# A change to a kernel

A Trainium2 kernel in raw Bass. Each change is traced through the code before it is run; then its result is given, and at the end why.

## The inputs

From the reference program:

~~~python
kernel_name = 'mk_adj_ffn_d1_adj_r2_6966b3'
~~~

The reference program's inputs, by name, type and shape:

~~~text
x: float32 [32, 256, 256]
adj: float32 [32, 256, 256]
L0_gnn_W1: float32 [256, 256]
L0_gnn_b1: float32 [256]
L0_gnn_W2: float32 [256, 256]
L0_gnn_b2: float32 [256]
L0_gnn_W3: float32 [256, 256]
L0_gnn_b3: float32 [256]
L0_ffn_W_hash: float32 [4, 256]
L0_ffn_W1: float32 [64, 256, 1024]
L0_ffn_b1: float32 [64, 1024]
L0_ffn_W2: float32 [64, 1024, 256]
L0_ffn_b2: float32 [64, 256]
~~~

## The kernel

This version passes the check below. Parts that the changes do not touch are left out, as marked.

~~~python
import concourse.bass as bass
from concourse import mybir
from contextlib import ExitStack
def gnn_then_hash_routed_experts(
    nc: bass.Bass,
    x: bass.AP,
    adj: bass.AP,
    gw1: bass.AP,
    gb1: bass.AP,
    gw2: bass.AP,
    gb2: bass.AP,
    gw3: bass.AP,
    gb3: bass.AP,
    w_hash: bass.AP,
    ew1: bass.AP,
    eb1: bass.AP,
    ew2: bass.AP,
    eb2: bass.AP,
    out: bass.AP,
):
    fp32 = mybir.dt.float32
    fp32r = mybir.dt.float32r
    bf16 = mybir.dt.bfloat16
    i32 = mybir.dt.int32
    ALU = mybir.AluOpType
    ACT = mybir.ActivationFunctionType
    AX = mybir.AxisListType
    P = 128
    B, N, D = x.shape
    E, _, F = ew1.shape
    K = 2
    T = B * N
    CAP = -(-(T * K * 5) // (E * 4))
    EPS = 1e-5
    BUCKET_SCALE = 8.0
    PAIRS = B // 2
    TPP = 2 * N // P
    KD = D // P
    NT = T // P
    JF = F // P
    WIDTHS = [128, 192, 256, CAP]
    PLAIN = 192
    HIDDEN_RING = 4
    FILL = P
    STRIDE = CAP + FILL
    CB = -(-CAP // P)
    SPARE = CB * P
    ROW = D + 4
    ID, WEIGHT = D, D + 1
    DROPPED = float(1 << 20)
    U = 4
    HALF = E // 2
    SENT = 16 * CB
    def blocks(w):
        return [(c, min(P, w - c * P)) for c in range(-(-w // P))]
    rows_hbm = nc.dram_tensor("expert_rows", (E * STRIDE, ROW), fp32, kind="Internal").ap()
# ... lines 57 to 59 left out
    with ctx:
        def sb(name, shape, dt=fp32):
            return ctx.enter_context(nc.sbuf_tensor(name, shape, dt))
        def sem(name):
            return ctx.enter_context(nc.semaphore(name))
# ... lines 65 to 69 left out
        with ExitStack() as first:
            def sb1(name, shape, dt=fp32):
                return first.enter_context(nc.sbuf_tensor(name, shape, dt))
# ... lines 73 to 143 left out
        ps = ctx.enter_context(nc.psum_tensor("ps", [P, 8, 512], fp32))
        T_BANK, Y_BANK, H1_BANK, S2_BANK, H2_BANK, S3_BANK, O3_BANK = 0, 1, 2, 3, 0, 1, 2
        PREFIX = ps[:, 3, 0:TPP * E]
        COUNTS = ps[:, 7, 0:E]
        XT_BANKS, H_BANK, H_BANKS, Y_BANK2 = ps[:, 0:2, :], 2, 4, 6
        def bank(b, g):
            return ps[:, 4 * g + b, :].rearrange("p (k n) -> p k n", k=2)
        def y_bank(c, m):
            return ps[0:m, Y_BANK2 + c // 2, (c % 2) * D:(c % 2) * D + D]
        S = {n: sem(n) for n in """
            adj_loaded x_loaded consts_in eb1_loaded consts_made
            adj_t_ps y_ps h1_ps s2_ps h2_ps s3_ps o3_ps
            gw1_hi gw1_lo adj_hi adj_lo y_lo s2_lo s3_lo adj_t_sb y_sb h1_sb s2_sb h2_sb s3_sb x1_made
            xn_made xb3_made scale_step shift_step scale_made scale2_made var_made newton_step cnt_made prefix_ps prefix_read run_made
            slots_made rows_made rows_copied x1_stored spare_zeroed rows_known y_bias total_ps count_made b1_ps b1_sb dve_step pool_step
# ... lines 159 to 167 left out
        N_CONSTS = 8
        block = ctx.enter_context(nc.Block())
        def expert(j, u):
            return 2 * j + u // 2 + HALF * (u % 2)
        def later(j, u, d):
            return j + (u + d) // U, (u + d) % U
        def uses(j, u):
            return 2 * j + u // 2 + 1
        def rounds_sent(eng, j, u, d):
            at, place = later(j, u, d)
            eng.wait_ge(y_sent[place], SENT * (at + 1))
        def counts_of(eng, which, j, ahead):
            n = U + (0 if is_last(j, E // U) else ahead)
            return nc.values_load_multi_w_load_instructions(
                count[0:1, bass.ds(U * j, n)], engines=(which,), min_val=0, max_val=CAP)[1]
        def by_width(eng, n, body):
            with eng.If(n < WIDTHS[0] + 1):
                body(WIDTHS[0])
            with eng.Else():
                with eng.If(n < WIDTHS[2] + 1):
                    with eng.If(n < WIDTHS[1] + 1):
                        body(WIDTHS[1])
                    with eng.Else():
                        body(WIDTHS[2])
                with eng.Else():
                    body(WIDTHS[3])
        def rounds(eng, body):
            body(0)
            with eng.Fori(1, E // U - 1) as j:
                body(j)
            body(E // U - 1)
        def pairs(eng, body):
            body(0)
            with eng.Fori(1, PAIRS - 1) as i:
                body(i)
            body(PAIRS - 1)
        def passed(eng):
            eng.sem_inc(S["passed"], 1)
        def is_first(i):
            return isinstance(i, int) and i == 0
        def is_last(i, n):
            return isinstance(i, int) and i == n - 1
        @block.sync
        def _(sp):
            def load_x(i):
                sp.dma_start(x_in[:, :, :], x_tok[bass.ds(i * 2 * N, 2 * N), :].rearrange(
                    "(t p) d -> p t d", p=P)).then_inc(S["x_loaded"], 16)
            def load_adj(i):
                sp.dma_start(adj_in[:, :, :], adj_tok[bass.ds(i * 2 * N, 2 * N), :].rearrange(
                    "(t p) d -> p t d", p=P)).then_inc(S["adj_loaded"], 16)
            def store_x1(i):
                sp.wait_ge(S["x1_made"], 2 * i + 2)
                sp.dma_start(out[bass.ds(i * 2 * N, 2 * N), :].rearrange("(t p) d -> p t d", p=P),
                             x1[:, :, :]).then_inc(S["x1_stored"], 16)
            def load_w1(j, u):
                sp.dma_start(w1_sb[:, u, :, :], ew1[expert(j, u)].rearrange(
                    "(k p) f -> p k f", p=P)).then_inc(w1_loaded[u], 16)
            def load_w2(j, u, h):
                sp.dma_start(w2_half[:, h, :, :], ew2[expert(j, u), h * F // 2:(h + 1) * F // 2, :].rearrange(
                    "(f p) d -> p f d", p=P)).then_inc(w2_loaded[h], 16)
            def load_b2(j, u):
                sp.dma_start(eb2_bc[:, u % 2, :], eb2[expert(j, u), :].partition_broadcast(
                    P)).then_inc(b2_loaded[u % 2], 16)
# ... lines 231 to 239 left out
            for k in range(K):
                sp.dma_start(hash_bc[:, k, :], w_hash[k, :].partition_broadcast(P)).then_inc(S["consts_in"], 16)
            sp.dma_start(eb1_in, eb1).then_inc(S["eb1_loaded"], 16)
            sp.wait_ge(S["consts_made"], 1)
# ... lines 244 to 249 left out
            load_b2(0, 0)
            with sp.Fori(1, PAIRS) as i:
                sp.wait_ge(S["adj_t_ps"], 2 * i)
                load_adj(i)
# ... lines 254 to 256 left out
                store_x1(i - 1)
            store_x1(PAIRS - 1)
            def fill(j, u, n):
                sp.dma_start(rows_hbm[bass.ds(expert(j, u) * STRIDE + n, FILL), :],
                             empty_row[:, :]).then_inc(filled[u], 16)
            def load_rows(j, u, n):
# ... lines 263 to 265 left out
                def body(w):
                    full, rest = w // P, w % P
                    if full:
                        sp.dma_start(xr[:, u, 0:full, :], rows_hbm[bass.ds(row, full * P), :].rearrange(
                            "(c p) d -> p c d", p=P)).then_inc(xr_loaded[u], 16 if rest else 32)
                    if rest:
                        sp.dma_start(xr[0:rest, u, full, :], rows_hbm[bass.ds(
                            row + full * P, rest), :]).then_inc(xr_loaded[u], 16 if full else 32)
                by_width(sp, n, body)
            sp.wait_ge(S["count_made"], 1)
# ... lines 276 to 285 left out
            def round_of_loads(j):
                n = first_counts if is_first(j) else counts_of(sp, mybir.EngineType.SP, j, U)
                for u in range(U):
                    i = U * j + u
                    if not (is_last(j, E // U) and u == 3):
                        for h in range(2):
                            sp.wait_ge(w2_lo[h], i + 1)
# ... lines 293 to 295 left out
                        load_b2(*later(j, u, 1))
                    if not is_last(j, E // U):
                        fill(*later(j, u, U), n[u + U])
                    if not (is_last(j, E // U) and u >= 1):
                        if not (is_first(j) and u == 0):
                            sp.wait_ge(S["hid_ps"], JF * i)
# ... lines 302 to 307 left out
            for u in range(U):
                sp.wait_ge(y_sent[u], SENT * (E // U))
        @block.gpsimd
        def _(pool):
            nc.gpsimd.memset(xr[:, :, :, :], 0.0)
            nc.gpsimd.memset(ones_f[:, :], 1.0)
            nc.gpsimd.memset(ones_b[:, :], 1.0)
            nc.gpsimd.memset(run_cnt[:, :], 0.0)
            nc.gpsimd.memset(minus_half[:, :], -0.5)
            nc.gpsimd.memset(payload[:, :, :, :], 1.0 / K)
            nc.gpsimd.memset(empty_row[:, :], 0.0).then_inc(S["pool_step"], 1)
            pool.wait_ge(S["pool_step"], 1)
            nc.gpsimd.memset(empty_row[:, ID:ID + 1], float(T))
            nc.gpsimd.affine_select(out=ident[:, :], in_=ones_f[:, :], compare_op=ALU.is_equal, fill=0.0, base=0,
                                    pattern=[[-1, P]], channel_multiplier=1)
            nc.gpsimd.affine_select(out=before[:, :], in_=ones_b[:, :], compare_op=ALU.is_gt, fill=0.0, base=0,
                                    pattern=[[1, P]], channel_multiplier=-1)
            nc.gpsimd.iota(expert_no[:, :], pattern=[[1, E]], base=0, channel_multiplier=0,
                           allow_small_or_imprecise_dtypes=True)
            nc.gpsimd.iota(spare_no[:, :], pattern=[[P, CB]], base=0, channel_multiplier=1,
                           allow_small_or_imprecise_dtypes=True)
            nc.gpsimd.iota(token_no[:, :, :], pattern=[[TPP * P, PAIRS], [P, TPP]], base=0, channel_multiplier=1,
                           allow_small_or_imprecise_dtypes=True).then_inc(S["consts_made"], 1)
            pool.wait_ge(S["consts_in"], 16 * N_CONSTS)
            def add_b3(i):
                pool.wait_ge(S["x_loaded"], 16 * (i + 1))
                if not is_first(i):
                    pool.wait_ge(S["x1_made"], 2 * i)
                nc.gpsimd.tensor_tensor(xb3[:, :, :], x_in[:, :, :],
                                        gb3_bc[:, :].unsqueeze(1).to_broadcast([P, TPP, D]),
                                        ALU.add).then_inc(S["xb3_made"], 1)
            def count_pair(i):
                pool.wait_ge(S["prefix_ps"], i + 1)
                nc.gpsimd.tensor_tensor(two_cnt[:, :, :], tile_cnt[:, 0:2, :], tile_cnt[:, 2:4, :],
                                        ALU.add).then_inc(S["pool_step"], 1)
                pool.wait_ge(S["pool_step"], 2 * i + 2)
                nc.gpsimd.tensor_tensor(run_cnt[:, :], run_cnt[:, :], two_cnt[:, 0, :], ALU.add).then_inc(S["pool_step"], 1)
                pool.wait_ge(S["pool_step"], 2 * i + 3)
                nc.gpsimd.tensor_tensor(run_cnt[:, :], run_cnt[:, :], two_cnt[:, 1, :], ALU.add).then_inc(S["run_made"], 1)
                pool.wait_ge(S["run_made"], i + 1)
            def send_rows(i, k):
                if k == 1:
                    pool.wait_ge(S["rows_copied"], i + 1)
                pool.wait_ge(S["slots_made"], i + 1)
                passed(pool)
                for t in range(TPP):
                    c = k * TPP + t
                    nc.gpsimd.indirect_dma_start(
                        out=rows_hbm, out_offset=bass.IndirectOffsetOnAxis(ap=slot[:, c:c + 1], axis=0),
                        in_=payload[:, k, t, :], in_offset=None, bounds_check=E * STRIDE - 1,
                        oob_is_err=False).then_inc(rows_sent[k], 16)
            def scales(which, n):
                r = rstd[:, which, :, :]
                at = 4 * (n - 1)
                def step(ins, k):
                    ins.then_inc(S["newton_step"], 1)
                    pool.wait_ge(S["newton_step"], at + k)
                pool.wait_ge(S["var_made"], n)
                step(nc.gpsimd.tensor_tensor(r[:, 0, :], var_e[:, which, :], minus_half[:, :], ALU.pow), 1)
                step(nc.gpsimd.tensor_tensor(r[:, 1, :], r[:, 0, :], r[:, 0, :], ALU.mult), 2)
                step(nc.gpsimd.tensor_tensor(r[:, 2, :], r[:, 1, :], var_e[:, which, :], ALU.mult), 3)
                passed(pool)
                step(nc.gpsimd.tensor_scalar(r[:, 1, :], r[:, 2, :], -0.5, 1.5, ALU.mult, ALU.add), 4)
                return nc.gpsimd.tensor_tensor(r[:, 3, :], r[:, 0, :], r[:, 1, :], ALU.mult)
            def first_scales(i, n):
                scales(0, n).then_inc(S["scale_step"], 1)
                pool.wait_ge(S["scale_step"], i + 1)
                nc.gpsimd.tensor_tensor(shift[:, :], mv[:, 0, :, 0], rstd[:, 0, 3, :],
                                        ALU.mult).then_inc(S["shift_step"], 1)
                pool.wait_ge(S["shift_step"], i + 1)
                passed(pool)
                nc.gpsimd.tensor_scalar(shift[:, :], shift[:, :], -1.0, None, ALU.mult).then_inc(S["scale_made"], 1)
            def second_scales(n):
                scales(1, n).then_inc(S["scale2_made"], 1)
            first_scales(0, 1)
            def pair_of_graphs(i):
                if not is_first(i):
                    second_scales(2 * i + 1)
                add_b3(i)
                if not is_first(i) and not (isinstance(i, int) and i == 1):
                    send_rows(i - 2, 1)
                if not is_last(i, PAIRS):
                    first_scales(i + 1, 2 * i + 2)
                if not is_first(i):
                    count_pair(i - 1)
                    send_rows(i - 1, 0)
            for i in range(2):
                pair_of_graphs(i)
            with pool.Fori(2, PAIRS - 1) as i:
                pair_of_graphs(i)
            pair_of_graphs(PAIRS - 1)
            second_scales(2 * PAIRS)
            send_rows(PAIRS - 2, 1)
            def w1_lo_parts(j, u):
                for q in range(4):
                    pool.wait_ge(S["w1_hi"], 2 * (U * j + u) + q // 2 + 1)
                    cols = slice(q * F // 4, (q + 1) * F // 4)
                    nc.gpsimd.tensor_tensor(w1_lo[:, u % 2, :, cols], w1_sb[:, u, :, cols],
                                            w1_hi[:, u % 2, :, cols].bitcast(fp32), ALU.subtract).then_inc(S["w1_lo"], 1)
            def w2_lo_half(j, u):
                pool.wait_ge(S["w2_hi"], 2 * (U * j + u) + 2)
                nc.gpsimd.tensor_tensor(w2_low[:, u % 2, JF // 2:, :], w2_half[:, 1, :, :],
                                        w2_hi[:, u % 2, JF // 2:, :].bitcast(fp32), ALU.subtract).then_inc(w2_lo[1], 1)
            w1_lo_parts(0, 0)
            w2_lo_half(0, 0)
            count_pair(PAIRS - 1)
            for k in range(K):
                send_rows(PAIRS - 1, k)
            pool.wait_ge(S["x1_stored"], 16 * PAIRS)
            pool.wait_ge(S["spare_zeroed"], 16)
            pool.wait_ge(S["count_made"], 1)
            passed(pool)
            def send_results(j, u, n):
                def body(w):
                    if not (is_first(j) and u == 0):
                        rounds_sent(pool, j, u, -1)
                    pool.wait_ge(S["y_made"], U * j + u + 1)
                    passed(pool)
                    cs = blocks(w)
                    for c, m in cs:
                        nc.gpsimd.indirect_dma_start(
                            out=out, out_offset=bass.IndirectOffsetOnAxis(ap=row_i[0:m, u, c:c + 1], axis=0),
                            in_=y_out[0:m, u % 2, c, :], in_offset=None, bounds_check=T + SPARE - 1,
                            compute_op=ALU.add).then_inc(y_sent[u], SENT - 16 * (len(cs) - 1) if c == 0 else 16)
                by_width(pool, n, body)
            def w1_lo_where_split(j, u, n):
                with pool.If(n > PLAIN):
                    w1_lo_parts(j, u)
                with pool.Else():
                    pool.wait_ge(S["w1_hi"], 2 * (U * j + u) + 2)
                    passed(pool)
                    for q in range(4):
                        pool.drain().then_inc(S["w1_lo"], 1)
            first_counts = counts_of(pool, mybir.EngineType.Pool, 0, 2)
            w1_lo_where_split(0, 1, first_counts[1])
            def round_of_sends(j):
                n = first_counts if is_first(j) else counts_of(pool, mybir.EngineType.Pool, j, 2)
                for u in range(U):
                    if not (is_last(j, E // U) and u == 3):
                        w2_lo_half(*later(j, u, 1))
                    if not (is_last(j, E // U) and u >= 2):
                        w1_lo_where_split(*later(j, u, 2), n[u + 2])
                    send_results(j, u, n[u])
            rounds(pool, round_of_sends)
        @block.scalar
        def _(act):
            act.wait_ge(S["consts_in"], 16 * N_CONSTS)
            def out_of_psum(to, frm, ready, done, g_no):
                act.wait_ge(ready, g_no + 1)
                nc.scalar.copy(to, frm).then_inc(done, 1)
            def relu_out(to, g, b, bias, ready, done, g_no):
                act.wait_ge(ready, g_no + 1)
                for hb in range(KD):
                    last = nc.scalar.activation(to[:, g, hb, :], bank(b, g)[:, hb, :], ACT.Relu,
                                                bias=bias[:, hb:hb + 1])
                last.then_inc(done, 1)
# ... lines 464 to 466 left out
            def normalise(i, ts):
                if ts[0] == 0:
                    act.wait_ge(S["scale_made"], i + 1)
                for t in ts:
                    last = nc.scalar.activation(xn[:, t, :], x_in[:, t, :], ACT.Identity,
                                                scale=rstd[:, 0, 3, t:t + 1], bias=shift[:, t:t + 1])
                last.then_inc(S["xn_made"], 1)
            normalise(0, (0, 1))
            normalise(0, (2, 3))
            def copy_rows(i):
                act.wait_ge(S["rows_made"], i + 1)
                if not is_first(i):
                    act.wait_ge(rows_sent[1], 16 * TPP * i)
                nc.scalar.copy(payload[:, 1, :, 0:D], payload[:, 0, :, 0:D]).then_inc(S["rows_copied"], 1)
            def adjacencies_out(i):
                for g in range(2):
                    out_of_psum(adj_t[:, g, :, :], bank(T_BANK, g), S["adj_t_ps"], S["adj_t_sb"], 2 * i + g)
            adjacencies_out(0)
            def pair_of_graphs(i):
                for g in range(2):
                    if not is_first(i):
                        act.wait_ge(S["o3_ps"], 2 * (i - 1) + g + 1)
                    out_of_psum(adj_hi[:, g, :, :], bank(T_BANK, g), S["adj_t_ps"], S["adj_hi"], 2 * i + g)
                for g in range(2):
                    out_of_psum(y_hi[:, g, :, :], bank(Y_BANK, g), S["y_ps"], S["y_sb"], 2 * i + g)
                for g in range(2):
                    relu_out(h1_t, g, H1_BANK, gb1_sb, S["h1_ps"], S["h1_sb"], 2 * i + g)
                for g in range(2):
                    out_of_psum(s2_hi[:, g, :, :], bank(S2_BANK, g), S["s2_ps"], S["s2_sb"], 2 * i + g)
                for g in range(2):
                    relu_out(h2_t, g, H2_BANK, gb2_sb, S["h2_ps"], S["h2_sb"], 2 * i + g)
                if not is_first(i):
                    copy_rows(i - 1)
                for g in range(2):
                    out_of_psum(s3_hi[:, g, :, :], bank(S3_BANK, g), S["s3_ps"], S["s3_sb"], 2 * i + g)
                    if not is_last(i, PAIRS):
                        normalise(i + 1, (2 * g, 2 * g + 1))
                if not is_last(i, PAIRS):
                    adjacencies_out(i + 1)
            pairs(act, pair_of_graphs)
            def w2_hi_parts(j, u):
                i = U * j + u
                if not (is_first(j) and u < 2):
                    act.wait_ge(S["down_done"], i - 1)
                for h in range(2):
                    act.wait_ge(w2_loaded[h], 16 * (i + 1))
                    nc.scalar.copy(w2_hi[:, u % 2, h * JF // 2:(h + 1) * JF // 2, :],
                                   w2_half[:, h, :, :]).then_inc(S["w2_hi"], 1)
# ... lines 515 to 518 left out
            w2_hi_parts(0, 0)
            copy_rows(PAIRS - 1)
            act.wait_ge(S["count_made"], 1)
            act.wait_ge(S["b1_sb"], 1)
            passed(act)
            def round_of_gelus(j):
                n = counts_of(act, mybir.EngineType.Activation, j, 0)
                for u in range(U):
                    i = U * j + u
                    bias = bass.ds(expert(j, u), 1)
                    def body(w):
# ... lines 530 to 542 left out
                        if not (is_first(j) and u == 0):
                            act.wait_ge(S["y_made"], i)
                        for c, m in blocks(P if w <= P else CAP):
                            last = nc.scalar.activation(y_bias[0:m, c, :], eb2_bc[0:m, u % 2, :], ACT.Copy,
                                                        scale=xr[0:m, u, c, WEIGHT:WEIGHT + 1])
                        last.then_inc(S["y_bias"], 1)
                    by_width(act, n[u], body)
                    if not (is_last(j, E // U) and u == 3):
                        w2_hi_parts(*later(j, u, 1))
            rounds(act, round_of_gelus)
        @block.vector
        def _(dve):
            PER_PAIR = 2 + 4 + 12
            made = {"base": 0, "n": 0}
            def step(ins):
                made["n"] += 1
                ins.then_inc(S["dve_step"], 1)
                dve.wait_ge(S["dve_step"], made["base"] + made["n"])
            def variances(which, src):
                for t in range(TPP):
                    last = nc.vector.bn_stats(stats[:, t, :], src(t))
                step(last)
                passed(dve)
                for t in range(TPP):
                    last = nc.vector.bn_aggr(mv[:, which, t, :], stats[:, t, :])
                step(last)
                nc.vector.tensor_scalar(var_e[:, which, :], mv[:, which, :, 1], EPS, None,
                                        ALU.add).then_inc(S["var_made"], 1)
            def lo_part(lo, frm, hi, hi_made, made_now, i, g):
                dve.wait_ge(S[hi_made], 2 * i + g + 1)
                nc.vector.tensor_tensor(lo[:, g, :, :], frm, hi[:, g, :, :].bitcast(fp32),
                                        ALU.subtract).then_inc(S[made_now], 1)
            def adj_and_y_lo(i):
                for g in range(2):
                    lo_part(y_lo, bank(Y_BANK, g), y_hi, "y_sb", "y_lo", i, g)
                    lo_part(adj_lo, adj_t[:, g, :, :], adj_hi, "adj_hi", "adj_lo", i, g)
            def s2_lo_of(i, g):
                lo_part(s2_lo, bank(S2_BANK, g), s2_hi, "s2_sb", "s2_lo", i, g)
            def s3_lo_of(i, g):
                lo_part(s3_lo, bank(S3_BANK, g), s3_hi, "s3_sb", "s3_lo", i, g)
            def first_variances(i):
                dve.wait_ge(S["x_loaded"], 16 * (i + 1))
                if not is_first(i):
                    dve.wait_ge(S["xn_made"], 2 * i)
                variances(0, lambda t: x_in[:, t, :])
            def residual(i):
                dve.wait_ge(S["xb3_made"], i + 1)
                if not is_first(i):
                    dve.wait_ge(S["x1_stored"], 16 * i)
                for g in range(2):
                    dve.wait_ge(S["o3_ps"], 2 * i + g + 1)
                    nc.vector.tensor_tensor(x1[:, 2 * g:2 * g + 2, :], bank(O3_BANK, g),
                                            xb3[:, 2 * g:2 * g + 2, :], ALU.add).then_inc(S["x1_made"], 1)
                dve.wait_ge(S["x1_made"], 2 * i + 2)
                passed(dve)
            def second_norm(i):
                variances(1, lambda t: x1[:, t, :])
                if not is_last(i, PAIRS):
                    adj_and_y_lo(i + 1)
                dve.wait_ge(S["scale2_made"], i + 1)
                if not is_first(i):
                    dve.wait_ge(rows_sent[0], 16 * TPP * i)
                for t in range(TPP):
                    last = nc.vector.tensor_scalar(payload[:, 0, t, 0:D], x1[:, t, :], mv[:, 1, t, 0:1],
                                                   rstd[:, 1, 3, t:t + 1], ALU.subtract, ALU.mult)
                last.then_inc(S["rows_made"], 1)
                dve.wait_ge(S["rows_made"], i + 1)
                for k in range(K):
                    if k == 1 and not is_last(i, PAIRS):
                        s2_lo_of(i + 1, 0)
                        if not is_last(i, PAIRS - 1):
                            first_variances(i + 2)
                        s2_lo_of(i + 1, 1)
                    for t in range(TPP):
                        c = k * TPP + t
                        last = nc.vector.tensor_tensor_reduce(
                            out=prod[:, c, :], in0=payload[:, 0, t, 0:D], in1=hash_bc[:, k, :], scale=1.0,
                            scalar=0.0, op0=ALU.mult, op1=ALU.add, accum_out=score[:, c:c + 1])
                step(last)
                step(nc.vector.tensor_scalar(floor_i[:, 0, :], score[:, :], BUCKET_SCALE, None, ALU.mult))
                step(nc.vector.tensor_copy(floor_f[:, 0, :], floor_i[:, 0, :]))
                step(nc.vector.scalar_tensor_tensor(out=floor_f[:, 1, :], in0=score[:, :], scalar=BUCKET_SCALE,
                                                    in1=floor_f[:, 0, :], op0=ALU.mult, op1=ALU.is_lt))
                step(nc.vector.tensor_tensor(floor_f[:, 2, :], floor_f[:, 0, :], floor_f[:, 1, :], ALU.subtract))
                step(nc.vector.tensor_copy(floor_i[:, 1, :], floor_f[:, 2, :]))
                step(nc.vector.tensor_scalar(floor_i[:, 2, :], floor_i[:, 1, :], E - 1, None, ALU.bitwise_and))
                step(nc.vector.tensor_copy(bucket[:, :], floor_i[:, 2, :]))
                step(nc.vector.tensor_tensor(same[:, :], bucket[:, 0:TPP], bucket[:, TPP:2 * TPP], ALU.is_equal))
                step(nc.vector.tensor_tensor(
                    onehot[:, :, :, :].rearrange("p k t e -> p (k t) e"),
                    bucket[:, :].unsqueeze(2).to_broadcast([P, K * TPP, E]),
                    expert_no[:, :].unsqueeze(1).to_broadcast([P, K * TPP, E]), ALU.is_equal))
                if not is_first(i):
                    dve.wait_ge(S["run_made"], i)
                nc.vector.tensor_tensor(tile_cnt[:, :, :], onehot[:, 0, :, :], onehot[:, 1, :, :],
                                        ALU.add).then_inc(S["cnt_made"], 1)
            def slots(i, between=lambda: None):
                dve.wait_ge(S["prefix_ps"], i + 1)
                if not is_first(i):
                    for k in range(K):
                        dve.wait_ge(rows_sent[k], 16 * TPP * i)
                nc.vector.tensor_tensor(
                    picked[:, :].rearrange("p (k c) -> p k c", k=K),
                    onehot[:, :, :, :].rearrange("p k t e -> p k (t e)"),
                    PREFIX.unsqueeze(1).to_broadcast([P, K, TPP * E]), ALU.mult).then_inc(S["prefix_read"], 1)
                dve.wait_ge(S["prefix_read"], i + 2)
                step(nc.vector.tensor_reduce(pos[:, 0, :], picked[:, :].rearrange("p (c e) -> p c e", e=E), AX.X, ALU.add))
                between()
                step(nc.vector.tensor_tensor(pos[:, 0, TPP:2 * TPP], pos[:, 0, TPP:2 * TPP], same[:, :], ALU.add))
                nc.vector.scalar_tensor_tensor(out=pos[:, 1, :], in0=bucket[:, :], scalar=float(STRIDE),
                                               in1=pos[:, 0, :], op0=ALU.mult, op1=ALU.add)
                nc.vector.tensor_scalar(pos[:, 2, :], pos[:, 0, :], float(CAP), DROPPED, ALU.is_ge, ALU.mult)
                step(nc.vector.scalar_tensor_tensor(out=both[:, 0, :], in0=pos[:, 0, TPP:2 * TPP], scalar=float(CAP),
                                                    in1=same[:, :], op0=ALU.is_lt, op1=ALU.mult))
                nc.vector.tensor_scalar(both[:, 1, :], same[:, :], float(T), None, ALU.mult)
                number = token_no[:, bass.ds(i, 1), :].rearrange("p o t -> p (o t)")
                nc.vector.tensor_scalar(payload[:, 0, :, WEIGHT], both[:, 0, :], 1.0 / K, 1.0 / K, ALU.mult, ALU.add)
                nc.vector.tensor_copy(payload[:, 0, :, ID], number)
                step(nc.vector.tensor_tensor(slot[:, :], pos[:, 1, :], pos[:, 2, :], ALU.add))
                nc.vector.tensor_tensor(payload[:, 1, :, ID], both[:, 1, :], number,
                                        ALU.max).then_inc(S["slots_made"], 1)
                dve.wait_ge(S["slots_made"], i + 1)
            dve.sem_inc(S["prefix_read"], 1)
            first_variances(0)
            dve.wait_ge(S["gw1_hi"], 1)
            nc.vector.tensor_tensor(gw1_lo[:, :, :], gw1_sb[:, :, :], gw1_hi[:, :, :].bitcast(fp32),
                                    ALU.subtract).then_inc(S["gw1_lo"], 1)
            adj_and_y_lo(0)
            def pair_of_graphs(i):
                at = made["n"]
                if not isinstance(i, int):
                    made["base"] = (i - 1) * PER_PAIR
                if is_first(i):
                    first_variances(1)
                if not is_first(i):
                    s3_lo_of(i, 0)
                    slots(i - 1, lambda: s3_lo_of(i, 1))
                else:
                    for g in range(2):
                        s2_lo_of(i, g)
                    for g in range(2):
                        s3_lo_of(i, g)
                residual(i)
                second_norm(i)
                if not isinstance(i, int):
                    assert made["n"] - at == PER_PAIR, (made["n"] - at, PER_PAIR)
                    made["base"], made["n"] = 0, made["n"] + (PAIRS - 4) * PER_PAIR
            pair_of_graphs(0)
            with dve.Fori(1, PAIRS - 2) as i:
                pair_of_graphs(i)
            pair_of_graphs(PAIRS - 2)
            pair_of_graphs(PAIRS - 1)
            slots(PAIRS - 1)
            dve.wait_ge(S["total_ps"], 1)
            nc.vector.tensor_scalar(count[:, :].rearrange("p (a h) -> p h a", h=2),
                                    COUNTS.rearrange("p (h a) -> p h a", h=2), float(CAP), None,
                                    ALU.min).then_inc(S["count_made"], 1)
            dve.wait_ge(S["count_made"], 1)
            passed(dve)
            def hidden_parts(j, u, n):
                i = U * j + u
                def body(w):
                    for g in range(JF // 2):
# ... lines 706 to 710 left out
                        if w <= PLAIN:
                            nc.vector.tensor_copy(h_hi[:, fs, 0:w], ring).then_inc(S["hid_hi"], 1)
                        else:
                            dve.sem_inc(S["hid_hi"], 1)
                        dve.wait_ge(S["hid_hi"], JF // 2 * i + g + 1)
                        nc.vector.tensor_tensor(h_lo[:, fs, 0:w], ring, h_hi[:, fs, 0:w].bitcast(fp32),
                                                ALU.subtract).then_inc(S["hid_lo"], 1)
                by_width(dve, n, body)
            def rows_out(j, u, n):
                i = U * j + u
                def body(w):
# ... lines 722 to 724 left out
                    if w > PLAIN:
                        nc.vector.tensor_copy(xt_hi[:, u % 2, :, 0:w], XT_BANKS[:, :, 0:w]).then_inc(S["xt_hi"], 1)
                        dve.wait_ge(S["xt_hi"], i + 1)
                        nc.vector.tensor_tensor(xt_lo[:, u % 2, :, 0:w], XT_BANKS[:, :, 0:w],
                                                xt_hi[:, u % 2, :, 0:w].bitcast(fp32),
                                                ALU.subtract).then_inc(S["xt_sb"], 1)
                    else:
                        for k, done in enumerate((S["xt_hi"], S["xt_sb"])):
                            nc.vector.tensor_copy(xt[:, u % 2, k, 0:w], XT_BANKS[:, k, 0:w]).then_inc(done, 1)
                by_width(dve, n, body)
            def w1_hi_parts(j, u, n):
                with dve.If(n > PLAIN):
                    dve.wait_ge(w1_loaded[u], 16 * (j + 1))
                    for h in range(2):
                        cols = slice(h * F // 2, (h + 1) * F // 2)
                        nc.vector.tensor_copy(w1_hi[:, u % 2, :, cols], w1_sb[:, u, :, cols]).then_inc(S["w1_hi"], 1)
                with dve.Else():
                    for h in range(2):
                        dve.drain().then_inc(S["w1_hi"], 1)
            def w2_lo_half(j, u):
                dve.wait_ge(S["w2_hi"], 2 * (U * j + u) + 1)
                nc.vector.tensor_tensor(w2_low[:, u % 2, 0:JF // 2, :], w2_half[:, 0, :, :],
                                        w2_hi[:, u % 2, 0:JF // 2, :].bitcast(fp32), ALU.subtract).then_inc(w2_lo[0], 1)
            def results_out(j, u, n):
                i = U * j + u
                ids = xr[:, u, :, ID:ID + 1].rearrange("p c o -> p (c o)")
                dve.wait_ge(S["xt_ps"], i + 1)
                nc.vector.scalar_tensor_tensor(out=row_no[:, u % 2, :], in0=ids, scalar=float(T),
                                               in1=spare_no[:, :], op0=ALU.is_ge, op1=ALU.mult).then_inc(S["rows_known"], 1)
                if not (is_first(j) and u < 2):
                    rounds_sent(dve, j, u, -2)
                dve.wait_ge(S["rows_known"], i + 1)
                nc.vector.tensor_tensor(row_i[:, u, :], row_no[:, u % 2, :], ids, ALU.add)
                def weigh(c, m):
                    return nc.vector.scalar_tensor_tensor(
                        out=y_out[0:m, u % 2, c, :], in0=y_bank(c, m), scalar=xr[0:m, u, c, WEIGHT:WEIGHT + 1],
                        in1=y_bias[0:m, c, :], op0=ALU.mult, op1=ALU.add)
                def body(rows):
                    dve.wait_ge(S["y_bias"], i + 1)
                    dve.wait_ge(S["down_done"], i + 1)
                    for c, m in blocks(rows):
                        last = weigh(c, m)
                    last.then_inc(S["y_made"], 1)
# ... lines 768 to 771 left out
            def one_count(j, u):
                return nc.values_load_multi_w_load_instructions(
                    count[0:1, bass.ds(U * j + u, 1)], engines=(mybir.EngineType.DVE,), min_val=0, max_val=CAP)[1][0]
            w2_lo_half(0, 0)
# ... lines 776 to 779 left out
            def round_of_results(j):
                n = list(first_counts) if is_first(j) else [one_count(j, 0), one_count(j, 1)]
                for u in range(U):
                    hidden_parts(j, u, n[u])
                    if not (is_last(j, E // U) and u >= 2):
                        n.append(one_count(j, u + 2))
                        rows_out(*later(j, u, 2), n[u + 2])
                        w1_hi_parts(*later(j, u, 2), n[u + 2])
                    if not (is_last(j, E // U) and u == 3):
                        w2_lo_half(*later(j, u, 1))
                    results_out(j, u, n[u])
            rounds(dve, round_of_results)
        @block.tensor
        def _(pe):
# ... lines 794 to 796 left out
            def product(to, lhs, rhs, done):
                for b in range(KD):
                    for k in range(KD):
                        last = nc.tensor.matmul(to[:, b, :], lhs(k, b), rhs(k), start=(k == 0), stop=(k == KD - 1))
                last.then_inc(done, 1)
            def half(b):
                return slice(b * P, b * P + P)
            def split_product(to, lhs, rhs, done):
                for b in range(KD):
                    for k in range(KD):
                        for at, (l, m) in enumerate(((0, 0), (0, 1), (1, 0))):
                            last = nc.tensor.matmul(to[:, b, :], lhs(l, k, b), rhs(m, k), start=(k == 0 and at == 0),
                                                    stop=(k == KD - 1 and at == 2))
                last.then_inc(done, 1)
            for f in range(JF):
                last = nc.tensor.transpose(ps[:, 3, f * E:f * E + E], eb1_in[:, f * P:f * P + P], ident[0:E, 0:E])
            last.then_inc(S["b1_ps"], 1)
            def prefix(i):
                pe.wait_ge(S["cnt_made"], i + 1)
                if not is_first(i):
                    pe.wait_ge(S["run_made"], i)
                nc.tensor.matmul(PREFIX, before[:, :], tile_cnt[:, :, :].rearrange("p t e -> p (t e)"),
                                 start=True, stop=False)
                for t in range(TPP - 1):
                    nc.tensor.matmul(PREFIX[:, (t + 1) * E:], ones_b[:, :],
                                     tile_cnt[:, t, :].unsqueeze(1).to_broadcast([P, TPP - 1 - t, E]),
                                     start=False, stop=False)
                nc.tensor.matmul(PREFIX, ones_b[:, :], run_cnt[:, :].unsqueeze(1).to_broadcast([P, TPP, E]),
                                 start=False, stop=True).then_inc(S["prefix_ps"], 1)
            def adjacencies_in(i):
                pe.wait_ge(S["adj_loaded"], 16 * (i + 1))
                for g in range(2):
                    for mb in range(KD):
                        for nb in range(KD):
                            last = nc.tensor.transpose(bank(T_BANK, g)[:, mb, half(nb)],
                                                       adj_in[:, 2 * g + nb, half(mb)], ident[:, :])
                    last.then_inc(S["adj_t_ps"], 1)
            adjacencies_in(0)
            def pair_of_graphs(i):
                for g in range(2):
                    pe.wait_ge(S["xn_made"], 2 * i + g + 1)
                    pe.wait_ge(S["adj_t_sb"], 2 * i + g + 1)
                    product(bank(Y_BANK, g), lambda k, b: xn[:, 2 * g + k, half(b)],
                            lambda k: adj_t[:, g, k, :], S["y_ps"])
                for g in range(2):
                    if is_first(i) and g == 0:
                        pe.wait_ge(S["gw1_lo"], 1)
                    pe.wait_ge(S["y_lo"], 2 * i + g + 1)
                    if not is_first(i):
                        pe.wait_ge(S["x1_made"], 2 * (i - 1) + g + 1)
                    split_product(bank(H1_BANK, g), lambda p, k, b: (gw1_hi, gw1_lo)[p][:, k, half(b)],
                                  lambda p, k: (y_hi, y_lo)[p][:, g, k, :], S["h1_ps"])
                for g in range(2):
                    pe.wait_ge(S["h1_sb"], 2 * i + g + 1)
                    if is_first(i):
                        pe.wait_ge(S["b1_sb"], 1)
                    elif g == 0:
                        pe.wait_ge(S["prefix_read"], i)
                    product(bank(S2_BANK, g), lambda k, b: h1_t[:, g, k, half(b)],
                            lambda k: gw2_sb[:, k, :], S["s2_ps"])
                for g in range(2):
                    pe.wait_ge(S["adj_lo"], 2 * i + g + 1)
                    pe.wait_ge(S["s2_lo"], 2 * i + g + 1)
                    split_product(bank(H2_BANK, g), lambda p, k, b: (s2_hi, s2_lo)[p][:, g, k, half(b)],
                                  lambda p, k: (adj_hi, adj_lo)[p][:, g, k, :], S["h2_ps"])
                for g in range(2):
                    pe.wait_ge(S["h2_sb"], 2 * i + g + 1)
                    product(bank(S3_BANK, g), lambda k, b: h2_t[:, g, k, half(b)],
                            lambda k: gw3_sb[:, k, :], S["s3_ps"])
                    if g == 0 and not is_first(i):
                        prefix(i - 1)
                if not is_last(i, PAIRS):
                    adjacencies_in(i + 1)
                for g in range(2):
                    pe.wait_ge(S["s3_lo"], 2 * i + g + 1)
                    split_product(bank(O3_BANK, g), lambda p, k, b: (adj_hi, adj_lo)[p][:, g, k, half(b)],
                                  lambda p, k: (s3_hi, s3_lo)[p][:, g, k, :], S["o3_ps"])
            pairs(pe, pair_of_graphs)
            prefix(PAIRS - 1)
            pe.wait_ge(S["run_made"], PAIRS)
            nc.tensor.matmul(COUNTS, ones_b[:, :], run_cnt[:, :], start=True, stop=True).then_inc(S["total_ps"], 1)
            pe.wait_ge(S["count_made"], 1)
            passed(pe)
            def rows_in(j, u):
                pe.wait_ge(xr_loaded[u], 32 * (j + 1))
                if not (is_first(j) and u == 0):
                    pe.wait_ge(S["xt_sb"], U * j + u)
                for c, m in blocks(CAP):
                    for k in range(KD):
                        last = nc.tensor.transpose(XT_BANKS[:, k, c * P:c * P + m], xr[0:m, u, c, half(k)],
                                                   ident[0:m, 0:m])
                last.then_inc(S["xt_ps"], 1)
            def up(j, u, w):
                i = U * j + u
                pe.wait_ge(w1_loaded[u], 16 * (j + 1))
                pe.wait_ge(S["xt_sb"], i + 1)
                for f in range(JF):
                    if w > PLAIN:
                        pe.wait_ge(S["w1_lo"], 4 * i + f // 2 + 1)
                    if not (is_first(j) and u == 0 and f < H_BANKS):
                        pe.wait_ge(S["gelu_done"], JF * i + f + 1 - H_BANKS)
                    to = ps[:, H_BANK + f % H_BANKS, 0:w]
                    if w > PLAIN:
                        parts = [(wp[:, u % 2, k, half(f)], xp[:, u % 2, k, 0:w]) for k in range(KD)
                                 for wp, xp in ((w1_hi, xt_hi), (w1_hi, xt_lo), (w1_lo, xt_hi))]
                    else:
                        parts = [(w1_sb[:, u, k, half(f)], xt[:, u % 2, k, 0:w]) for k in range(KD)]
                    for at, (lhs, rhs) in enumerate(parts):
# ... lines 905 to 923 left out
            def round_of_products(j):
                n = counts_of(pe, mybir.EngineType.PE, j, 0)
                for u in range(U):
                    def body(w):
                        up(j, u, w)
                        if not (is_last(j, E // U) and u >= 2):
                            rows_in(*later(j, u, 2))
                        down(j, u, w)
                    by_width(pe, n[u], body)
            rounds(pe, round_of_products)
_INS = ['x', 'adj', 'L0_gnn_W1', 'L0_gnn_b1', 'L0_gnn_W2', 'L0_gnn_b2', 'L0_gnn_W3', 'L0_gnn_b3',
        'L0_ffn_W_hash', 'L0_ffn_W1', 'L0_ffn_b1', 'L0_ffn_W2', 'L0_ffn_b2']
_OUTS = [((32 * 256 + 384, 256), 'float32')]
def kernel(**inputs):
# ... lines 938 to 943 left out
    for name in _INS:
        a = _np.ascontiguousarray(inputs[name])
        arrays[f"in_{name}_dram"] = a
        args.append(nc.dram_tensor(f"in_{name}_dram", a.shape, _mybir.dt.from_np(a.dtype), kind="ExternalInput").ap())
    for i, (shape, dtype) in enumerate(_OUTS):
        dt = _mybir.dt.from_np(_np.dtype(dtype))
        args.append(nc.dram_tensor(f"out_{i}_dram", shape, dt, kind="ExternalOutput").ap())
    gnn_then_hash_routed_experts(nc, *args)
    r = _run(nc, [arrays], core_ids=[0])
    got = tuple(r.results[0][f"out_{i}_dram"] for i in range(len(_OUTS)))
    return got[0][:32 * 256].reshape(32, 256, 256)
~~~

## The check

Each version is built for the chip and then run in the instruction-level simulator with its race detector on. The run must end, and the outputs must be finite and agree with the reference within bounds. A version can fail by a data race, a semaphore race, a deadlock, NaN or inf, wrong values, a read of memory that it has not written, or a refusal by the build. The simulator fills memory that was never written with NaN and refuses most reads of bytes that still belong to an earlier tile.

## Change 1, to the kernel above

~~~diff
--- before.py
+++ after.py
@@ -380,10 +380,16 @@
             def second_scales(n):
                 scales(1, n).then_inc(S["scale2_made"], 1)
             first_scales(0, 1)
+            def adjacency_lo(i):
+                for g in range(2):
+                    pool.wait_ge(S["adj_hi"], 2 * i + g + 1)
+                    nc.gpsimd.tensor_tensor(adj_lo[:, g, :, :], adj_t[:, g, :, :], adj_hi[:, g, :, :].bitcast(fp32),
+                                            ALU.subtract).then_inc(S["adj_lo"], 1)
             def pair_of_graphs(i):
                 if not is_first(i):
                     second_scales(2 * i + 1)
                 add_b3(i)
+                adjacency_lo(i)
                 if not is_first(i) and not (isinstance(i, int) and i == 1):
                     send_rows(i - 2, 1)
                 if not is_last(i, PAIRS):
@@ -572,10 +578,8 @@
                 dve.wait_ge(S[hi_made], 2 * i + g + 1)
                 nc.vector.tensor_tensor(lo[:, g, :, :], frm, hi[:, g, :, :].bitcast(fp32),
                                         ALU.subtract).then_inc(S[made_now], 1)
-            def adj_and_y_lo(i):
-                for g in range(2):
-                    lo_part(y_lo, bank(Y_BANK, g), y_hi, "y_sb", "y_lo", i, g)
-                    lo_part(adj_lo, adj_t[:, g, :, :], adj_hi, "adj_hi", "adj_lo", i, g)
+            def y_lo_of(i, g):
+                lo_part(y_lo, bank(Y_BANK, g), y_hi, "y_sb", "y_lo", i, g)
             def s2_lo_of(i, g):
                 lo_part(s2_lo, bank(S2_BANK, g), s2_hi, "s2_sb", "s2_lo", i, g)
             def s3_lo_of(i, g):
@@ -598,7 +602,8 @@
             def second_norm(i):
                 variances(1, lambda t: x1[:, t, :])
                 if not is_last(i, PAIRS):
-                    adj_and_y_lo(i + 1)
+                    for g in range(2):
+                        y_lo_of(i + 1, g)
                 dve.wait_ge(S["scale2_made"], i + 1)
                 if not is_first(i):
                     dve.wait_ge(rows_sent[0], 16 * TPP * i)
@@ -607,17 +612,22 @@
                                                    rstd[:, 1, 3, t:t + 1], ALU.subtract, ALU.mult)
                 last.then_inc(S["rows_made"], 1)
                 dve.wait_ge(S["rows_made"], i + 1)
-                for k in range(K):
-                    if k == 1 and not is_last(i, PAIRS):
-                        s2_lo_of(i + 1, 0)
-                        if not is_last(i, PAIRS - 1):
-                            first_variances(i + 2)
-                        s2_lo_of(i + 1, 1)
-                    for t in range(TPP):
-                        c = k * TPP + t
-                        last = nc.vector.tensor_tensor_reduce(
-                            out=prod[:, c, :], in0=payload[:, 0, t, 0:D], in1=hash_bc[:, k, :], scale=1.0,
-                            scalar=0.0, op0=ALU.mult, op1=ALU.add, accum_out=score[:, c:c + 1])
+                def scores(cs):
+                    for c in cs:
+                        ins = nc.vector.tensor_tensor_reduce(
+                            out=prod[:, c, :], in0=payload[:, 0, c % TPP, 0:D], in1=hash_bc[:, c // TPP, :],
+                            scale=1.0, scalar=0.0, op0=ALU.mult, op1=ALU.add, accum_out=score[:, c:c + 1])
+                    return ins
+                if is_last(i, PAIRS):
+                    last = scores(range(K * TPP))
+                else:
+                    scores(range(3))
+                    s2_lo_of(i + 1, 0)
+                    scores(range(3, 6))
+                    s2_lo_of(i + 1, 1)
+                    last = scores(range(6, K * TPP))
+                    if not is_last(i, PAIRS - 1):
+                        first_variances(i + 2)
                 step(last)
                 step(nc.vector.tensor_scalar(floor_i[:, 0, :], score[:, :], BUCKET_SCALE, None, ALU.mult))
                 step(nc.vector.tensor_copy(floor_f[:, 0, :], floor_i[:, 0, :]))
@@ -667,7 +677,8 @@
             dve.wait_ge(S["gw1_hi"], 1)
             nc.vector.tensor_tensor(gw1_lo[:, :, :], gw1_sb[:, :, :], gw1_hi[:, :, :].bitcast(fp32),
                                     ALU.subtract).then_inc(S["gw1_lo"], 1)
-            adj_and_y_lo(0)
+            for g in range(2):
+                y_lo_of(0, g)
             def pair_of_graphs(i):
                 at = made["n"]
                 if not isinstance(i, int):
@@ -863,10 +874,10 @@
                     pe.wait_ge(S["h2_sb"], 2 * i + g + 1)
                     product(bank(S3_BANK, g), lambda k, b: h2_t[:, g, k, half(b)],
                             lambda k: gw3_sb[:, k, :], S["s3_ps"])
-                    if g == 0 and not is_first(i):
-                        prefix(i - 1)
                 if not is_last(i, PAIRS):
                     adjacencies_in(i + 1)
+                if not is_first(i):
+                    prefix(i - 1)
                 for g in range(2):
                     pe.wait_ge(S["s3_lo"], 2 * i + g + 1)
                     split_product(bank(O3_BANK, g), lambda p, k, b: (adj_hi, adj_lo)[p][:, g, k, half(b)],
~~~

### Trace

**1. The hunks, in order.**
- Pool gains `adjacency_lo(i)`. It reads `adj_t` and `adj_hi`, writes `adj_lo`, waits `adj_hi` and increments `adj_lo`.
- Pool calls it after `add_b3(i)`.
- DVE's `adj_and_y_lo` becomes `y_lo_of` (bank `Y_BANK`, `y_hi`, `y_lo`). DVE no longer waits on `adj_hi`.
- `second_norm` calls `y_lo_of(i + 1, g)` for both g.
- The eight score reductions are regrouped 3/3/2 around `s2_lo_of(i + 1, 0)` and `s2_lo_of(i + 1, 1)`. `first_variances(i + 2)` moves behind the last group and ahead of `step(last)` (`stats`, `mv`, `var_e`, `dve_step`).
- The DVE prologue calls `y_lo_of(0, g)`.
- PE's `prefix(i - 1)` moves from between the two S3 products to after `adjacencies_in(i + 1)` (PSUM bank 3, `prefix_ps`).

**2. Operands of the new Pool instruction.** `adj_lo`, `adj_t` and `adj_hi` are indexed `[:, g, :, :]`. The PSUM views are separate names (`bank(...)`), and ACT copies `bank(T_BANK, g)` into both `adj_t` and `adj_hi`. The allocations are in left-out lines, but the use as matmul operands puts the tensors in SBUF, since TensorE reads from there. The Trainium skill's GPSIMD page forbids only PSUM here. The same form, with a `.bitcast(fp32)` second input and `ALU.subtract`, is `w1_lo_parts` on Pool. The operands are legal.

**3. Can Pool overwrite `adj_lo` while PE still reads it?** For pair i, Pool waits `adj_hi` >= 2i+g+1. ACT makes that copy only after `act.wait_ge(S["o3_ps"], 2 * (i - 1) + g + 1)`. With i=1, g=0, this is o3_ps >= 1, which is PE's last use of `adj_lo[:, 0]` for pair 0. At a middle trip, i=5, g=1, it is o3_ps >= 10. The chain PE, ACT, Pool orders the overwrite.

**4. Can ACT rewrite `adj_t` or `adj_hi` under Pool's read?** `adjacencies_out(i + 1)` waits `adj_t_ps` >= 2(i+1)+g+1. PE produces that in `adjacencies_in(i + 1)`, after its own `pe.wait_ge(S["adj_lo"], 2 * i + g + 1)` for both g. Pool's reads are therefore complete. `adj_hi` for i+1 waits o3 of pair i, which is later still. The two `adj_lo` increments per pair come from one engine in g order, so the thresholds 2i+1 and 2i+2 keep their meaning.

**5. Does the new Pool wait close a cycle?** At i=0, Pool has done `first_scales(0, 1)`. ACT can then run `normalise(0, ...)`, `adjacencies_out(0)` and the `adj_hi` copies, so Pool continues to `first_scales(1, 2)`. At i=5, Pool needs `adj_hi` 11 and 12. ACT must have left pair 4, whose `normalise(5, ...)` needs scale_made 6. That comes from `first_scales(5, 10)` in Pool's pair 4, already past. Its `copy_rows(3)` needs rows_sent[1] of rows up to 2, sent by `send_rows(2, 1)` in Pool's pair 4. The last trip has the same shape. No cycle is found.

**6. Moved `prefix`.** PE pair i now waits adj_loaded 16(i+2) before cnt_made i. `load_adj(i + 1)` needs adj_t_ps 2i+2, produced one pair earlier, and the store of x1 for pair i-1, whose x1_made 2i PE already awaited before H1. The waits guarding the x load are in left-out lines. DVE's `slots(i - 1)` waits prefix_ps i after `s3_lo_of(i, 0)`, and PE needs neither s3_lo before `prefix`. Bank 3 is still free: S2 of g=0 has been read by ACT and by DVE's `s2_lo`, both awaited before H2. In every pair but the last, bank 3 is not written again until `prefix_read` is awaited in the next pair. This move is clean.

**7. Removed DVE waits on `adj_hi`.** DVE no longer touches `adj_t`, `adj_hi` or `adj_lo`. Its read of bank Y still has `y_sb`, and PE's H1 still awaits `y_lo`. Nothing else leaned on the removed wait.

**8. Where does the increment of `step(last)` land now?** `step` does `made["n"] += 1`, `ins.then_inc(S["dve_step"], 1)`, then a wait for base+n. Each earlier use names the instruction just issued. The old loop left `last` at the final reduction, issued after `first_variances`. Now `last = scores(range(6, K * TPP))` is issued, `first_variances(i + 2)` follows, and only then comes `step(last)`. The increment belongs to the reduction for c=7, which is ahead of both variance steps in the queue.

Take i=0 and let m be the step count before this point. Program order with increments and waits:
- reduction c=7, +1 when complete;
- four `bn_stats` into `stats`, the last with +1; wait dve_step >= m+1;
- four `bn_aggr` reading `stats`, the last with +1; wait >= m+2;
- `tensor_scalar` reading `mv[:, 0, :, 1]` into `var_e`;
- wait >= m+3, emitted by `step(last)`.

**9. Does wait m+1 still cover `bn_stats`?** The reduction's completion alone brings dve_step to m+1, so the wait passes before the last `bn_stats` has signalled. `bn_aggr` then reads `stats` with no completion behind the write. Likewise m+2 is met by the reduction plus `bn_stats`, so `var_e` reads `mv` without awaiting `bn_aggr`. Does the engine's queue order cover it? The skill's VectorE page says strict start order and the DRAIN do not make a same-engine read-after-write safe, and asks for a semaphore (or, as measured, one intervening op). Between the `bn_stats` for t=3 and the `bn_aggr` for t=3 stand three others, but `bn_aggr` t=3 is directly followed by the `var_e` read. `passed(dve)` is a semaphore increment, not a wait on data.

**10. Is it certain, and do later waits repair it?** The shift occurs at i=0 and in every pair up to PAIRS-3, for any timing. The final wait m+3 restores the count, so the total per pair stays 2 + 2 + 10 + 4 = 18 = `PER_PAIR` and the assertion holds. `score` readers are covered. Only the stats-to-mv and mv-to-var_e links are uncovered. `second_norm`'s own variances keep immediate steps.

**11. Could it read as a semaphore race instead?** All `dve_step` increments come from one in-order engine, so which increment meets m+1 is fixed: the reduction's. The wait is not ambiguous; it is one too early. The consequence is two accesses to `stats`, and to `mv`, that no wait orders.

**12. Weighing.** The Pool move and the `prefix` move close on printed waits, the left-out waits guarding the x load apart. The deferred `step(last)` leaves `bn_stats`/`bn_aggr` and `bn_aggr`/`var_e` unordered on the first trip. The forecast is a data race reported on `stats` or `mv`. Stale values are possible too, but a race detector meets the unordered pair first.

Verdict before the run: it fails with a data race (chance of passing: 7 in 100).

### Result

The version failed with a data race.

~~~text
RaceCondition: Single-core race (core 0)
READ(stats) without proper synchronization with prior op WRITE(stats) which is DVE instruction #61, but this READ is only synchronized with DVE instructions through #60.
Prior Instruction I-5848 : DVE BNStats wait:S[xn_made]>=4 out=[dt.float32@stats_set:[[24, 128], [1, 6]]] in=[dt.float32@x_in_set:[[1024, 128], [1, 256]]] 
Current Instruction I-5854 : DVE BNStatsAggregate out=[dt.float32@mv_set:[[16, 128], [1, 2]]] in=[dt.float32@stats_set:[[24, 128], [1, 6]]] 
~~~

## Trying a fix

Steps 8 and 9 found it: the late `step(last)` adds the c=7 reduction's count, DVE #60, early enough to satisfy the wait meant for `bn_stats`. BNStats #61 therefore stays uncovered when I-5854 reads `stats`. The repair tried here is to count and await the reduction before `first_variances(i + 2)`.

~~~diff
--- before.py
+++ after.py
@@ -627,7 +627,7 @@
                     s2_lo_of(i + 1, 1)
                     last = scores(range(6, K * TPP))
-                    if not is_last(i, PAIRS - 1):
-                        first_variances(i + 2)
                 step(last)
+                if not is_last(i, PAIRS - 1) and not is_last(i, PAIRS):
+                    first_variances(i + 2)
                 step(nc.vector.tensor_scalar(floor_i[:, 0, :], score[:, :], BUCKET_SCALE, None, ALU.mult))
                 step(nc.vector.tensor_copy(floor_f[:, 0, :], floor_i[:, 0, :]))
~~~

Each `dve_step` increment again precedes its own wait: the reduction takes m+1, `bn_stats` m+2, `bn_aggr` m+3, so both `stats` and `mv` reads are covered. The last two pairs still skip `first_variances`, and the count per looped pair stays 18. The added wait needs only DVE's own reduction. What remains is a second fault in the Pool or `prefix` move, or in the left-out loads; the printed waits of both moves close, so passing is likely. Chance of passing: 88 in 100.

The patched version passed the check.

The run confirms that counting the reduction before `first_variances(i + 2)` closes the reported race, and no second fault showed; the patched version was not run on a chip. The patch cures the fault. The wait that the try calls added is not a new one: it is the wait of `step(last)`, which now stands ahead of the first `bn_stats` with the count m+1, where it stood behind the variances with m+3. The variances stay behind the last scores, as the change wanted. The Pool and `prefix` moves passed only together with it. No printed line shows another deferred `step`.

## Why change 1 failed

A wait for at least a count may be met without its producer if the increments do not reach the semaphore in the order in which the waits were numbered. That is the arithmetic of `step` in the code. In the old loop `first_variances(i + 2)` was issued before the last reductions, and `step(last)` came directly after them.

The Trainium skill's VectorE page says queue order and DRAIN do not make a same-engine read-after-write safe. The last `bn_aggr` is directly followed by the `var_e` read of `mv`, so a chip can be harmed there (not run).

The trace in hindsight. Step 8 found the late `step(last)`, and step 9 drew the consequence. The run confirms the `stats` link; its message names the first BNStats, where step 9 spoke of the last. The recounts hold: 2 + 2 + 10 + 4 = 18, o3_ps 10 at i=5, and scale_made 6 from `first_scales(5, 10)`. Step 2 leaned on left-out allocations and step 6 on left-out x-load waits, and both said so. The patched version keeps the Pool and `prefix` moves and passes, which supports steps 3 to 6 in the simulator. The second link, `mv` to `var_e`, was not reported by itself; the same reordering closes it.

To carry over. When an instruction's increment is attached through a saved handle, check that no other counted step on the same semaphore is issued between the instruction and the call that attaches it. Otherwise its early increment can satisfy the later steps' waits one producer too soon.
